# A change to a kernel

A Trainium2 kernel in Tile for eight cores. Each change is traced through the code before it is run; then its result is given, and at the end why.

## The inputs

From the reference program:

~~~python
kernel_name = 'mk_seq_preln_d1_jaxref_r4_b9e82a'
~~~

The reference program's inputs, by name, type and shape, before any split over the cores:

~~~text
L0_attn_qz: bfloat16 [4, 1024, 256]
L0_attn_ternary_factor_u: bfloat16 [1024, 256]
L0_attn_ternary_factor_v: bfloat16 [1024, 256]
L0_ffn_wq: bfloat16 [256, 256]
L0_ffn_wk: bfloat16 [256, 256]
L0_ffn_wv: bfloat16 [256, 256]
L0_ffn_wo: bfloat16 [256, 256]
L0_ffn_w1: bfloat16 [256, 1024]
L0_ffn_w2: bfloat16 [1024, 256]
L0_ffn_w3: bfloat16 [256, 1024]
L0_ffn_attn_norm_w: bfloat16 [256]
L0_ffn_ff_norm_w: bfloat16 [256]
L0_ffn_moe_norm_w: bfloat16 [256]
L0_ffn_router_w: bfloat16 [256, 8]
L0_ffn_ew1: bfloat16 [8, 256, 256]
L0_ffn_ew2: bfloat16 [8, 256, 256]
L0_ffn_ew3: bfloat16 [8, 256, 256]
~~~

## The kernel

This version passes the check below.

~~~python
import ml_dtypes
import numpy as np
import concourse.bass as bass
from concourse import mybir
from concourse.replica_groups import get_cc_xor_peer_info
BF = mybir.dt.bfloat16
F32 = mybir.dt.float32
ACTF = mybir.ActivationFunctionType
OP = mybir.AluOpType
AX = mybir.AxisListType
EPS = 1e-5
NEG = -30000.0
SAFE = (75.0 / (0.25 * 256.0 * 1.03)) ** 2
def input_shard_spec():
    return {
        "L0_attn_qz": (("core_a", "core_b"), None, None),
        "L0_attn_ternary_factor_u": ("hbm", None),
        "L0_attn_ternary_factor_v": ("hbm", None),
    }
def _tables():
    kc = np.zeros((128, 1024), np.float32)
    qc = np.zeros((2, 128, 512), np.float32)
    for i in range(4):
        kc[32 * i + 16, :] = 1.0
        for j in range(4):
            kc[32 * i + 17 + j, 512 + 128 * j : 512 + 128 * (j + 1)] = 1.0
            qc[0, 32 * i + 17 + j, 128 * j : 128 * (j + 1)] = NEG
    mask = np.where(np.arange(128)[None, :] > np.arange(128)[:, None], NEG, 0.0)
    b16 = ml_dtypes.bfloat16
    return kc, qc.astype(b16), mask.astype(b16)
def kernel(tc, ins, outs):
    nc = tc.nc
    out = outs[0]
    x = ins["L0_attn_qz"]
    kc_np, qc_np, mask_np = _tables()
    kc_d = nc.inline_tensor(kc_np[:, 512:1024].astype(ml_dtypes.bfloat16), name="kconst")
    kb_d = nc.inline_tensor(np.ascontiguousarray(kc_np[:, 0:1]), name="kbias")
    qc_d = nc.inline_tensor(qc_np, name="qconst")
    mk_d = nc.inline_tensor(mask_np, name="cmask")
    bones_np = np.kron(np.eye(4), np.ones((32, 32))).astype(np.float32)
    bo_d = nc.inline_tensor(bones_np, name="blockones")
    id_d = nc.inline_tensor(np.eye(128, dtype=np.float32), name="identf32")
    from contextlib import ExitStack
    with ExitStack() as es:
        sb = es.enter_context(tc.sbuf_pool(name="sb", bufs=1))
        wk = es.enter_context(tc.sbuf_pool(name="wk", bufs=4))
        ps_ctx = tc.psum_pool(name="ps", bufs=1)
        ps = ps_ctx.__enter__()
        def psF():
            return ps.tile([128, 1024], F32, name="F", tag="F", bufs=3)
        def psT():
            return ps.tile([128, 8, 128], BF, name="T", tag="F", bufs=3)
        def psT_f32():
            return ps.tile([128, 512], F32, name="Tf", tag="F", bufs=3)
        def psA():
            return ps.tile([128, 512], F32, name="A", tag="A", bufs=1)
        def psB():
            return ps.tile([128, 512], F32, name="B", tag="B", bufs=1)
        half = nc.sync.partition_id() % 2
        xl = sb.tile([128, 8, 256], BF, name="xl")
        xv = x[0].rearrange("(j two p) d -> two p j d", two=2, p=128)
        uf = sb.tile([128, 4, 256], BF, name="uf")
        vf = sb.tile([128, 4, 256], BF, name="vf")
        halfa = nc.scalar.partition_id() % 2
        nc.sync.dma_start(out=xl[:, 0:4, :], in_=xv[bass.ds(half, 1)].rearrange("o p j d -> (o p) j d"))
        xd = nc.scalar.dma_start(out=xl[:, 4:8, :], in_=xv[bass.ds(1 - halfa, 1)].rearrange("o p j d -> (o p) j d"))
        nc.sync.dma_start(out=uf[:], in_=ins["L0_attn_ternary_factor_u"].rearrange("(m p) d -> p m d", p=128))
        nc.scalar.dma_start(out=vf[:], in_=ins["L0_attn_ternary_factor_v"].rearrange("(m p) d -> p m d", p=128))
        recv = sb.tile([128, 8, 256], BF, name="recv")
        gath = sb.tile([128, 7, 4, 256], BF, name="gath")
        ident = sb.tile([128, 128], BF, name="ident")
        nc.vector.memset(ident[:], 0.0)
        nc.gpsimd.affine_select(out=ident[:], in_=ident[:], pattern=[[-1, 128]], compare_op=OP.not_equal,
                                fill=1.0, base=0, channel_multiplier=1)
        mhalf = sb.tile([128, 4], F32, name="mhalf")
        nc.vector.memset(mhalf[:], -0.5)
        def rsqrt(o, i, scale, n):
            nc.gpsimd.tensor_scalar(o, i, scale, EPS, OP.mult, OP.add)
            nc.gpsimd.tensor_tensor(o, o, mhalf[:, 0:n], OP.pow)
        def ln_stats(src, mv):
            st = wk.tile([128, 6], F32, name="bn")
            nc.vector.bn_stats(out=st[:], in_=src)
            nc.vector.bn_aggr(out=mv, in_=st[:])
        def busy(n, out, lhsT, rhs):
            for _ in range(n):
                nc.tensor.matmul(out, lhsT=lhsT, rhs=rhs, start=True, stop=True)
        fTt = sb.tile([128, 2, 2, 512], BF, name="fTt", tag="r12")
        fT = {"u": fTt[:, 0, :, :], "v": fTt[:, 1, :, :]}
        z = sb.tile([128, 8, 256], BF, name="z", tag="r4")
        mv1 = sb.tile([128, 8, 2], F32, name="mv1")
        rs1 = sb.tile([128, 8], F32, name="rs1")
        nm1 = sb.tile([128, 8], F32, name="nm1")
        zT = sb.tile([128, 2, 1024], BF, name="zT", tag="r5")
        table = sb.tile([128, 1], F32, name="table")
        every = {mybir.EngineType.PE, mybir.EngineType.Activation, mybir.EngineType.DVE, mybir.EngineType.Pool}
        with tc.manual_schedule(engines=every):
            nc.scalar.activation(table[:], mhalf[:, 0:1], ACTF.Sigmoid)
            Fw = psF()
            busy(38, Fw[:, 0:128], ident[:], ident[:])
            for nm, src in (("u", uf), ("v", vf)):
                tp = psT()
                for k in range(2):
                    for m in range(4):
                        nc.tensor.transpose(tp[:, 4 * k + m, :], src[:, m, k * 128 : (k + 1) * 128], ident[:])
                nc.scalar.copy(out=fT[nm], in_=tp[:].rearrange("p (k m) s -> p k (m s)", k=2))
            for hh in range(2):
                sl = slice(4 * hh, 4 * hh + 4)
                for i in range(4 * hh, 4 * hh + 4):
                    ln_stats(xl[:, i, :], mv1[:, i, :])
                rsqrt(rs1[:, sl], mv1[:, sl, 1], 1.0, 4)
            Fw = psF()
            busy(14, Fw[:, 0:128], ident[:], ident[:])
            tps = []
            for hh in range(2):
                sl = slice(4 * hh, 4 * hh + 4)
                nc.vector.scalar_tensor_tensor(out=nm1[:, sl], in0=mv1[:, sl, 0], scalar=-1.0, in1=rs1[:, sl],
                                               op0=OP.mult, op1=OP.mult)
                tp = psT()
                tps.append(tp)
                for i in range(4):
                    t = 4 * hh + i
                    if i % 2:
                        nc.scalar.activation(z[:, t, :], xl[:, t, :], ACTF.Identity, bias=nm1[:, t : t + 1],
                                             scale=rs1[:, t : t + 1])
                    else:
                        nc.vector.tensor_scalar(z[:, t, :], xl[:, t, :], mv1[:, t, 0:1], rs1[:, t : t + 1],
                                                OP.subtract, OP.mult)
                for i in range(4):
                    t = 4 * hh + i
                    for k in range(2):
                        nc.tensor.transpose(tp[:, 4 * k + i, :], z[:, t, k * 128 : (k + 1) * 128], ident[:])
            for hh in range(2):
                nc.vector.tensor_copy(zT[:, :, hh * 512 : (hh + 1) * 512],
                                      tps[hh][:].rearrange("p (k i) s -> p k (i s)", k=2))
        def late(ins_):
            tc.add_manual_dep(ins_.ins, xd.ins.name,
                              mybir.DependencyInfo(mybir.DependencyClass.Sync, mybir.DependencyReason.DATA),
                              reason="weights after the tokens")
        def wload(name, k, n, t=None):
            if t is None:
                t = sb.tile([128, k, n], BF, name="w_" + name)
            late(nc.sync.dma_start(out=t[:, :, :], in_=ins["L0_ffn_" + name].rearrange("(k p) n -> p k n", p=128)))
            return t
        wqk = sb.tile([128, 2, 2, 256], BF, name="wqk", tag="r14")
        wq_r = wload("wq", 2, 256, wqk[:, 0, :, :])
        wk_r = wload("wk", 2, 256, wqk[:, 1, :, :])
        wv = wload("wv", 2, 256)
        rw = wload("router_w", 2, 8)
        kc = sb.tile([128, 512], BF, name="kc")
        late(nc.sync.dma_start(out=kc[:], in_=kc_d[:]))
        kb = sb.tile([128, 1], F32, name="kb")
        late(nc.sync.dma_start(out=kb[:], in_=kb_d[:]))
        qc = sb.tile([128, 512], BF, name="qc")
        late(nc.sync.dma_start(out=qc[:], in_=qc_d[bass.ds(half, 1)].rearrange("o p q -> (o p) q")))
        cmask = sb.tile([128, 128], BF, name="cmask")
        late(nc.sync.dma_start(out=cmask[:], in_=mk_d[:]))
        bones = sb.tile([128, 128], F32, name="bones")
        late(nc.sync.dma_start(out=bones[:], in_=bo_d[:]))
        identf = sb.tile([128, 128], F32, name="identf")
        late(nc.sync.dma_start(out=identf[:], in_=id_d[:]))
        ew = {}
        for nm in ("ew1", "ew3", "ew2"):
            t = sb.tile([128, 8, 2, 256], BF, name=nm)
            late(nc.sync.dma_start(out=t[:], in_=ins["L0_ffn_" + nm].rearrange("e (k p) n -> p e k n", p=128)))
            ew[nm] = t
        wop = sb.tile([128, 4, 256], BF, name="wop")
        nc.gpsimd.memset(wop[:], 0.0)
        wo_v = ins["L0_ffn_wo"].rearrange("(g i d) n -> i d g n", g=4, i=4)
        for i in range(4):
            late(nc.sync.dma_start(out=wop[32 * i : 32 * i + 16, :, :], in_=wo_v[i]))
        nw = {}
        for nm in ("attn_norm_w", "ff_norm_w", "moe_norm_w"):
            t = sb.tile([128, 256], BF, name=nm)
            late(nc.sync.dma_start(out=t[:], in_=ins["L0_ffn_" + nm][:].partition_broadcast(128)))
            nw[nm] = t
        wqp = sb.tile([128, 2, 16, 32], BF, name="wqp")
        wkp = sb.tile([128, 2, 16, 32], BF, name="wkp")
        nc.gpsimd.memset(wqp[:], 0.0)
        nc.gpsimd.memset(wkp[:], 0.0)
        nc.gpsimd.tensor_copy(wqp[:, :, :, 0:16], wq_r.rearrange("p k (h d) -> p k h d", d=16))
        nc.gpsimd.tensor_copy(wkp[:, :, :, 0:16], wk_r.rearrange("p k (h d) -> p k h d", d=16))
        cnt = [0]
        def evict(o, i):
            cnt[0] += 1
            if cnt[0] % 2:
                nc.vector.tensor_copy(o, i)
            else:
                nc.scalar.copy(out=o, in_=i)
        UT = sb.tile([128, 4, 1024], BF, name="UT", tag="r1")
        VT = sb.tile([128, 4, 1024], BF, name="VT", tag="r2")
        Ut = sb.tile([128, 4, 8, 128], BF, name="Ut", tag="r3")
        Vt = sb.tile([128, 4, 8, 128], BF, name="Vt", tag="r9")
        def proj(dst, nm, hp, eng):
            F = psF()
            for n in range(2):
                for k in range(2):
                    nc.tensor.matmul(F[:, n * 512 : (n + 1) * 512], lhsT=fT[nm][:, k, hp * 128 : (hp + 1) * 128],
                                     rhs=zT[:, k, n * 512 : (n + 1) * 512], start=(k == 0), stop=(k == 1))
            if eng == "a":
                nc.scalar.copy(out=dst[:, hp, :], in_=F[:])
            else:
                nc.vector.tensor_copy(dst[:, hp, :], F[:])
        def projN(dst, nm, hp):
            F = psF()
            for t in range(8):
                for k in range(2):
                    nc.tensor.matmul(F[:, t * 128 : (t + 1) * 128], lhsT=zT[:, k, t * 128 : (t + 1) * 128],
                                     rhs=fT[nm][:, k, hp * 128 : (hp + 1) * 128], start=(k == 0), stop=(k == 1))
            nc.vector.tensor_copy(dst[:, hp, :, :].rearrange("p t r -> p (t r)"), F[:])
        def natT(dst, src, hp):
            nc.sync.dma_start_transpose(out=dst[:, hp, :, :], in_=src[:, hp, :])
        v1T = sb.tile([128, 4, 1024], BF, name="v1T", tag="r7")
        v2T = sb.tile([128, 4, 1024], BF, name="v2T", tag="r8")
        part1 = sb.tile([128, 1024], F32, name="part1", tag="r6")
        pairs = []
        for hp in range(4):
            for ti, th in enumerate((1, 0)):
                order = (0, 2, 4, 6) if ti == 0 else (4, 6, 0, 2)
                for pos, st in enumerate(order):
                    pairs.append((hp, th, st, ti, pos))
        live, sgT, acc = {}, {}, {}
        DIRECT = (6, 13, 20, 27, len(pairs) - 1)
        def do_F(p, j):
            hp, th, st, ti, pos = pairs[p]
            F = psF()
            for a in range(2):
                nc.tensor.matmul(F[:, a * 512 : (a + 1) * 512],
                                 lhsT=UT[a * 64 : (a + 1) * 64, hp, (st + j) * 128 : (st + j + 1) * 128],
                                 rhs=VT[a * 64 : (a + 1) * 64, hp, th * 512 : (th + 1) * 512],
                                 start=True, stop=True)
            if j == 0:
                live[p] = wk.tile([128, 2, 2, 512], BF, name="sg", tag="sg", bufs=4)
            sg = live[p]
            nc.scalar.activation(sg[:, j, :, :].rearrange("p a t -> p (a t)"), F[:], ACTF.Sigmoid, scale=1.0 / 1024.0)
            if j == 1 and p not in DIRECT:
                t = wk.tile([128, 2, 2, 4, 128], BF, name="sgT", tag="sgT", bufs=3)
                nc.sync.dma_start_transpose(out=t[:].rearrange("p u a c s -> p (u a c) s"),
                                            in_=sg[:].rearrange("p u a t -> p (u a t)"))
                sgT[p] = lambda a, tt: t[:, :, a, tt, :]
        def do_FT(p, j):
            hp, th, st, ti, pos = pairs[p]
            F = psF()
            for c in range(2):
                tt = 2 * j + c
                for a in range(2):
                    nc.tensor.matmul(F[:, a * 512 + c * 256 : a * 512 + (c + 1) * 256],
                                     lhsT=VT[a * 64 : (a + 1) * 64, hp, (th * 4 + tt) * 128 : (th * 4 + tt + 1) * 128],
                                     rhs=UT[a * 64 : (a + 1) * 64, hp, st * 128 : (st + 2) * 128],
                                     start=True, stop=True)
            if j == 0:
                t = wk.tile([128, 2, 2, 512], BF, name="sgD", tag="sgT", bufs=3)
                sgT[p] = lambda a, tt: t[:, tt // 2, a, (tt % 2) * 256 : (tt % 2) * 256 + 256]
                sgT[p, 0] = t
            nc.scalar.activation(sgT[p, 0][:, j, :, :].rearrange("p a n -> p (a n)"), F[:], ACTF.Sigmoid,
                                 scale=1.0 / 1024.0)
        def do_v2(p):
            hp, th, st, ti, pos = pairs[p]
            if pos == 0:
                acc["v2"] = psA()
            A = acc["v2"]
            for j in range(2):
                for a in range(2):
                    nc.tensor.matmul(A[a * 64 : (a + 1) * 64, :], lhsT=Ut[:, hp, st + j, a * 64 : a * 64 + 64],
                                     rhs=live[p][:, j, a, :], start=(pos == 0 and j == 0), stop=(pos == 3 and j == 1))
            if pos == 3:
                nc.vector.tensor_copy(v2T[:, hp, th * 512 : (th + 1) * 512], A[:])
        def do_v1(p):
            hp, th, st, ti, pos = pairs[p]
            if pos % 2 == 0:
                acc["v1"] = psB()
            B = acc["v1"]
            c = (pos % 2) * 256
            for tt in range(4):
                for a in range(2):
                    nc.tensor.matmul(B[a * 64 : (a + 1) * 64, c : c + 256],
                                     lhsT=Vt[:, hp, th * 4 + tt, a * 64 : a * 64 + 64],
                                     rhs=sgT[p](a, tt), start=(tt == 0), stop=(tt == 3))
            if pos % 2:
                c0 = (st // 4) * 512
                if ti == 0:
                    nc.vector.tensor_copy(part1[:, c0 : c0 + 512], B[:])
                else:
                    nc.vector.tensor_tensor(v1T[:, hp, c0 : c0 + 512], B[:], part1[:, c0 : c0 + 512], OP.add)
        Gs = sb.tile([128, 8, 256], BF, name="Gs", tag="r10")
        xg = sb.tile([128, 8, 256], F32, name="xg", tag="r11")
        xr = xg
        x2 = sb.tile([128, 8, 256], F32, name="x2", tag="r1")
        def do_G(t0):
            G = ps.tile([128, 2, 256], F32, name="G", tag="F", bufs=3)
            for i in range(2):
                n = 0
                for src, fac in ((v1T, uf), (v2T, vf)):
                    for hp in range(4):
                        nc.tensor.matmul(G[:, i, :], lhsT=src[:, hp, (t0 + i) * 128 : (t0 + i + 1) * 128],
                                         rhs=fac[:, hp, :], start=(n == 0), stop=(n == 7))
                        n += 1
            sl = slice(t0, t0 + 2)
            nc.scalar.activation(Gs[:, sl, :], G[:], ACTF.Copy, scale=1.0 / 1024.0)
            dst, addend = (x2, xr) if t0 < 4 else (xg, xl)
            nc.vector.scalar_tensor_tensor(out=dst[:, sl, :], in0=G[:], scalar=1.0 / 1024.0, in1=addend[:, sl, :],
                                           op0=OP.mult, op1=OP.add)
        def send(src_q):
            for arm in tc.SwitchCoreId([mybir.EngineType.Pool]):
                pr = get_cc_xor_peer_info(arm.logical, 1, node_id_4=arm.node_id_4)
                cc.remote_dma(recv[:, 4 * (1 - src_q) : 4 * (1 - src_q) + 4, :], Gs[:, 4 * src_q : 4 * src_q + 4, :],
                              remote_sem=cc.sems[src_q], pid=pr.peer_pid, routing_id=pr.peer_routing_id,
                              dma_engine_mask=pr.peer_dma_mask)
        flag = sb.tile([128, 1], mybir.dt.int32, name="flag")
        gsum = sb.tile([128, 4], F32, name="gsum")
        gmx = sb.tile([128, 1], F32, name="gmx")
        def bound(st):
            if st < 2:
                for g in (2 * st, 2 * st + 1):
                    gq = psT_f32()
                    for w, wt in enumerate((wqp, wkp)):
                        for k in range(2):
                            wg = wt[:, k, 4 * g : 4 * g + 4, :].rearrange("p h d -> p (h d)")
                            nc.tensor.matmul(gq[:, w * 128 : (w + 1) * 128], lhsT=wg, rhs=wg, start=(k == 0),
                                             stop=(k == 1))
                    gm = wk.tile([128, 128], F32, name="gm", tag="gm", bufs=2)
                    nc.vector.tensor_tensor(gm[:], gq[:, 0:128], bones[:], OP.mult)
                    nc.vector.tensor_tensor(gm[:], gm[:], gq[:, 128:256], OP.mult)
                    nc.vector.tensor_reduce(gsum[:, g : g + 1], gm[:], AX.X, OP.add)
            elif st == 2:
                gq = psT_f32()
                nc.tensor.matmul(gq[:, 0:4], lhsT=bones[:], rhs=gsum[:], start=True, stop=True)
                nc.vector.tensor_reduce(gmx[:], gq[:, 0:4], AX.X, OP.max)
            else:
                gq = psT_f32()
                nc.tensor.matmul(gq[0:1, 0:128], lhsT=gmx[:], rhs=identf[:], start=True, stop=True)
                nc.vector.tensor_reduce(gmx[0:1, :], gq[0:1, 0:128], AX.X, OP.max)
                nc.vector.tensor_scalar(gmx[0:1, :], gmx[0:1, :], SAFE, None, OP.is_le)
                nc.vector.tensor_scalar(flag[0:1, :], gmx[0:1, :], -1.0, 1.0, OP.mult, OP.add)
        LAG = 3
        NP = len(pairs)
        extra = {}
        for hp in range(1, 4):
            b0 = 8 * (hp - 1)
            extra[b0 + 2] = lambda hp=hp: proj(UT, "u", hp, "v")
            extra[b0 + 3] = lambda hp=hp: proj(VT, "v", hp, "v")
            if hp == 2:
                extra[b0 + 5] = lambda hp=hp: natT(Ut, UT, hp)
            else:
                extra[b0 + 5] = lambda hp=hp: projN(Ut, "u", hp)
            extra[b0 + 6] = lambda hp=hp: natT(Vt, VT, hp)
        for st, p in enumerate((25, 26, 27, 28)):
            extra[p] = lambda st=st: bound(st)
        with tc.manual_schedule(engines={mybir.EngineType.PE, mybir.EngineType.SP}):
            proj(UT, "u", 0, "v")
            proj(VT, "v", 0, "a")
            for p in range(NP + LAG):
                if p in DIRECT:
                    do_F(p, 0)
                    do_F(p, 1)
                    do_FT(p, 0)
                    do_FT(p, 1)
                elif p < NP:
                    do_F(p, 0)
                    do_F(p, 1)
                if p == 0:
                    projN(Ut, "u", 0)
                if p == 1:
                    projN(Vt, "v", 0)
                if p in extra:
                    extra[p]()
                if p == NP - 1:
                    warm = sb.tile([128, 1], BF, name="warm")
                    nc.scalar.activation(warm[:], live[p][:, 1, 1, 511:512], ACTF.Exp)
                if 1 <= p <= NP:
                    do_v2(p - 1)
                if p >= LAG:
                    do_v1(p - LAG)
                if p == NP:
                    do_G(4)
                if p == NP + 1:
                    do_G(6)
        w1 = wload("w1", 2, 1024)
        w3 = wload("w3", 2, 1024)
        w2 = wload("w2", 8, 256)
        cc = es.enter_context(
            tc.collective(replica_groups=[list(range(8))], shared_outs=[recv[:], gath[:]], sems=5)
        )
        unsafe = nc.values_load(flag[0:1, 0:1], engines=[mybir.EngineType.PE, mybir.EngineType.DVE],
                                min_val=0, max_val=1)
        send(1)
        cc.wait_inc(cc.sems[1], 16, acquire=[recv[:, 0:4, :]])
        for i in range(2):
            nc.vector.tensor_tensor(xr[:, 2 * i : 2 * i + 2, :], xl[:, 2 * i : 2 * i + 2, :],
                                    recv[:, 2 * i : 2 * i + 2, :], OP.add)
        with tc.manual_schedule(engines={mybir.EngineType.PE}):
            do_G(0)
            do_G(2)
        send(0)
        cc.wait_inc(cc.sems[0], 16, acquire=[recv[:, 4:8, :]])
        ps_ctx.__exit__(None, None, None)
        ps = es.enter_context(tc.psum_pool(name="ps2", bufs=1, reuse_waits="tile"))
        def psS():
            return ps.tile([128, 512], F32, name="S", tag="S", bufs=6)
        def psT():
            return ps.tile([128, 8, 128], BF, name="T", tag="S", bufs=6)
        def psA():
            return ps.tile([128, 512], F32, name="A", tag="A", bufs=1)
        def psB():
            return ps.tile([128, 512], F32, name="B", tag="B", bufs=1)
        z2 = sb.tile([128, 8, 256], BF, name="z2", tag="r4")
        z2f = sb.tile([128, 4, 256], F32, name="z2f", tag="r6")
        z2l = sb.tile([128, 4, 256], BF, name="z2l", tag="r13")
        mv2 = sb.tile([128, 8, 2], F32, name="mv2")
        rs2 = sb.tile([128, 8], F32, name="rs2")
        z2T = sb.tile([128, 2, 1024], BF, name="z2T", tag="r5")
        z2lT = sb.tile([128, 2, 512], BF, name="z2lT", tag="r14")
        KT = sb.tile([128, 4, 1024], BF, name="KT", tag="r2")
        QT = sb.tile([128, 4, 512], BF, name="QT", tag="r12")
        vp = sb.tile([128, 8, 16, 32], BF, name="vp", tag="r9")
        nc.gpsimd.memset(vp[:], 1.0)
        nm2 = sb.tile([128, 4], F32, name="nm2")
        zs = [0]
        def ln2_stats(t0):
            sl = slice(t0, t0 + 2)
            for t in (t0, t0 + 1):
                ln_stats(x2[:, t, :], mv2[:, t, :])
            rsqrt(rs2[:, sl], mv2[:, sl, 1], 1.0, 2)
        def ln2_z(t0):
            sl = slice(t0, t0 + 2)
            tp = psT()
            for i in range(2):
                t = t0 + i
                nc.vector.tensor_scalar(z2[:, t, :], x2[:, t, :], mv2[:, t, 0:1], rs2[:, t : t + 1],
                                        OP.subtract, OP.mult)
                for k in range(2):
                    nc.tensor.transpose(tp[:, 2 * k + i, :], z2[:, t, k * 128 : (k + 1) * 128], ident[:])
            if t0 < 4:
                nc.vector.scalar_tensor_tensor(out=nm2[:, sl], in0=mv2[:, sl, 0], scalar=-1.0, in1=rs2[:, sl],
                                               op0=OP.mult, op1=OP.mult)
            nc.vector.tensor_copy(z2T[:, :, t0 * 128 : (t0 + 2) * 128],
                                  tp[:, 0:4, :].rearrange("p (k i) s -> p k (i s)", k=2))
        def ln2_low(t0):
            sl = slice(t0, t0 + 2)
            for t in (t0, t0 + 1):
                nc.scalar.activation(z2f[:, t, :], x2[:, t, :], ACTF.Identity, bias=nm2[:, t : t + 1],
                                     scale=rs2[:, t : t + 1])
            nc.vector.tensor_tensor(z2l[:, sl, :], z2f[:, sl, :], z2[:, sl, :], OP.subtract)
        def ln2_peer(t0):
            sl = slice(t0, t0 + 2)
            nc.vector.tensor_tensor(x2[:, sl, :], xg[:, sl, :], recv[:, sl, :], OP.add)
            ln2_stats(t0)
            ln2_z(t0)
        def qproj():
            for g in range(4):
                F = psS()
                for k in range(2):
                    nc.tensor.matmul(F[:], lhsT=wqp[:, k, 4 * g : 4 * g + 4, :].rearrange("p h d -> p (h d)"),
                                     rhs=z2T[:, k, 0:512], start=(k == 0), stop=(k == 1))
                nc.vector.tensor_tensor(QT[:, g, :], F[:], qc[:], OP.add)
        def kproj(hh):
            for g in range(4):
                F = psS()
                for k in range(2):
                    nc.tensor.matmul(F[:], lhsT=wkp[:, k, 4 * g : 4 * g + 4, :].rearrange("p h d -> p (h d)"),
                                     rhs=z2T[:, k, hh * 512 : (hh + 1) * 512], start=(k == 0), stop=(k == 1))
                if hh == 0:
                    nc.scalar.activation(KT[:, g, 0:512], F[:], ACTF.Identity, bias=kb[:])
                else:
                    nc.vector.tensor_tensor(KT[:, g, 512:1024], F[:], kc[:], OP.add)
        def vproj(t0):
            F = psS()
            for i in range(2):
                for k in range(2):
                    nc.tensor.matmul(F[:, i * 256 : (i + 1) * 256], lhsT=z2T[:, k, (t0 + i) * 128 : (t0 + i + 1) * 128],
                                     rhs=wv[:, k, :], start=(k == 0), stop=(k == 1))
            nc.scalar.copy(out=vp[:, t0 : t0 + 2, :, 0:16], in_=F[:].rearrange("p (i h d) -> p i h d", i=2, d=16))
        def lowT():
            tp = psT()
            for k in range(2):
                for i in range(4):
                    nc.tensor.transpose(tp[:, 4 * k + i, :], z2l[:, i, k * 128 : (k + 1) * 128], ident[:])
            nc.vector.tensor_copy(z2lT[:], tp[:].rearrange("p (k i) s -> p k (i s)", k=2))
        gbc = sb.tile([128, 8, 512], BF, name="gbc", tag="r8")
        gateb = sb.tile([128, 4, 8], BF, name="gateb")
        def router():
            lg = psS()
            for i in range(4):
                n = 0
                for src in (z2T, z2lT):
                    for k in range(2):
                        nc.tensor.matmul(lg[:, i * 8 : (i + 1) * 8], lhsT=src[:, k, i * 128 : (i + 1) * 128], rhs=rw[:, k, :],
                                         start=(n == 0), stop=(n == 3))
                        n += 1
            lgv = lg[:, 0:32].rearrange("p (i e) -> p i e", e=8)
            lmax = sb.tile([128, 4], F32, name="lmax")
            nc.vector.tensor_reduce(lmax[:], lgv, AX.X, OP.max)
            ev = sb.tile([128, 4, 8], F32, name="ev")
            nc.vector.tensor_tensor(ev[:], lgv, lmax[:].unsqueeze(2).to_broadcast([128, 4, 8]), OP.subtract)
            nc.scalar.activation(ev[:], ev[:], ACTF.Exp)
            esum = sb.tile([128, 4], F32, name="esum")
            nc.vector.tensor_reduce(esum[:], ev[:], AX.X, OP.add)
            nc.vector.reciprocal(esum[:], esum[:])
            top = sb.tile([128, 4, 8], F32, name="top")
            rep = sb.tile([128, 4, 8], F32, name="rep")
            for i in range(4):
                nc.vector.max(out=top[:, i, :], in_=ev[:, i, :])
            nc.vector.memset(top[:, :, 2:8], -5.0)
            for i in range(4):
                nc.vector.match_replace(out=rep[:, i, :], in_to_replace=top[:, i, :], in_values=ev[:, i, :], imm_value=0.0)
            gate = sb.tile([128, 4, 8], F32, name="gate")
            nc.vector.tensor_tensor(gate[:], ev[:], rep[:], OP.subtract)
            nc.vector.tensor_tensor(gateb[:], gate[:], esum[:].unsqueeze(2).to_broadcast([128, 4, 8]), OP.mult)
        def gates(es_):
            for e in es_:
                gp = psS()
                for i in range(4):
                    nc.tensor.matmul(gp[:, i * 128 : (i + 1) * 128], lhsT=gateb[:, i, e : e + 1].to_broadcast([128, 128]),
                                     rhs=ident[:], start=True, stop=True)
                nc.scalar.activation(gbc[:, e, :], gp[:], ACTF.Copy, scale=0.5)
        def row_maxima():
            mx = wk.tile([128, 4, 2, 16], F32, name="mx", tag="mx", bufs=1)
            mpad = wk.tile([128, 16, 32], BF, name="mpad", tag="mpad", bufs=1)
            nc.vector.memset(mpad[:], 0.0)
            for j in range(4):
                n = (j + 1) * 128
                for h in range(16):
                    g, i = h // 4, h % 4
                    for w in range(2):
                        F = psS()
                        nc.tensor.matmul(F[:, 0:n], lhsT=QT[32 * i : 32 * i + 32, g, j * 128 : (j + 1) * 128],
                                         rhs=KT[32 * i : 32 * i + 32, g, w * 512 : w * 512 + n],
                                         start=True, stop=(w == 1), tile_position=(32 * i, 0))
                        if w == 0:
                            nc.tensor.matmul(F[:, j * 128 : n], lhsT=ident[:], rhs=cmask[:], start=False, stop=True,
                                             skip_group_check=True)
                        nc.vector.tensor_reduce(mx[:, j, w, h : h + 1], F[:, 0:n], AX.X, OP.max)
                nc.vector.tensor_tensor(mx[:, j, 0, :], mx[:, j, 0, :], mx[:, j, 1, :], OP.max)
                nc.vector.tensor_scalar(mpad[:, :, 16], mx[:, j, 0, :], -1.0, None, OP.mult)
                tp = psT()
                for g in range(4):
                    nc.tensor.transpose(tp[:, g, :], mpad[:, 4 * g : 4 * g + 4, :].rearrange("p h d -> p (h d)"), ident[:])
                nc.vector.tensor_tensor(QT[:, :, j * 128 : (j + 1) * 128], QT[:, :, j * 128 : (j + 1) * 128],
                                        tp[:, 0:4, :], OP.add)
        oT = sb.tile([128, 4, 512], BF, name="oT", tag="r10")
        pvs, Ps = {}, {}
        def att_S(st):
            hf, g, j = st
            q0 = 256 * hf
            lo = max(128 * j, q0)
            n = q0 + 256 - lo
            F = [psS() for _ in range(4)]
            for w in range(2):
                kt = 4 * w + j
                for i in range(4):
                    nc.tensor.matmul(F[i][:, w * 256 : w * 256 + n],
                                     lhsT=KT[32 * i : 32 * i + 32, g, kt * 128 : (kt + 1) * 128],
                                     rhs=QT[32 * i : 32 * i + 32, g, lo : lo + n],
                                     start=True, stop=True, tile_position=(32 * i, 0))
            P = wk.tile([128, 4, 2, 256], BF, name="P", tag="sg", bufs=4)
            for i in range(4):
                nc.scalar.activation(P[:, i, :, 0:n], F[i][:].rearrange("p (w n) -> p w n", w=2)[:, :, 0:n],
                                     ACTF.Exp, scale=0.25)
            if lo == 128 * j:
                nc.gpsimd.affine_select(out=P[:, :, 0, 0:128], in_=P[:, :, 0, 0:128],
                                        pattern=[[0, 4], [1, 128]], compare_op=OP.is_ge, fill=0.0,
                                        base=0, channel_multiplier=-1)
            Ps[st] = P
        def att_PV(st):
            hf, g, j = st
            q0 = 256 * hf
            lo = max(128 * j, q0)
            n = q0 + 256 - lo
            if j == 0:
                pvs[0] = psA()
            pv, P = pvs[0], Ps.pop(st)
            for w in (1, 0):
                kt = 4 * w + j
                for i in range(4):
                    nc.tensor.matmul(pv[32 * i : 32 * i + 32, lo - q0 : 256], lhsT=vp[:, kt, 4 * g + i, :],
                                     rhs=P[:, i, w, 0:n], start=(j == 0 and w == 1), stop=True,
                                     tile_position=(0, 32 * i), skip_group_check=True)
            if j == 2 * hf + 1:
                pT = wk.tile([128, 8, 32], F32, name="pT", tag="pT", bufs=2)
                nc.vector.transpose(pT[:].rearrange("p c r -> p (c r)"), pv[:, 0:256])
                rc = wk.tile([128, 8], F32, name="rc", tag="rc", bufs=2)
                nc.vector.reciprocal(rc[:], pT[:, :, 16])
                oN = wk.tile([128, 8, 32], BF, name="oN", tag="oN", bufs=2)
                nc.vector.tensor_tensor(oN[:], pT[:], rc[:].unsqueeze(2).to_broadcast([128, 8, 32]), OP.mult)
                nc.vector.transpose(oT[:, g, q0 : q0 + 256], oN[:].rearrange("p c r -> p (c r)"))
        def rms_scale(src):
            junk = wk.tile([128, 256], BF, name="junk", tag="junk", bufs=2)
            ss = wk.tile([128, 1], F32, name="ss", tag="ss", bufs=4)
            nc.scalar.activation(junk[:], src, ACTF.Square, accum_out=ss[:])
            rs = wk.tile([128, 1], F32, name="rs", tag="rs", bufs=4)
            rsqrt(rs[:], ss[:], 1.0 / 256.0, 1)
            return rs
        def glu(wa, wb, rhs, dst):
            H = [psS(), psS()]
            for w, wt in enumerate((wa, wb)):
                for m in range(2):
                    for k in range(2):
                        nc.tensor.matmul(H[w][:, m * 256 : (m + 1) * 256], lhsT=wt(k, m), rhs=rhs(k),
                                         start=(k == 0), stop=(k == 1))
            th_ = wk.tile([128, 2, 256], BF, name="th_", tag="th_", bufs=2)
            nc.scalar.activation(th_[:].rearrange("p m n -> p (m n)"), H[0][:], ACTF.Tanh, scale=0.5)
            am = wk.tile([128, 2, 256], BF, name="am", tag="am", bufs=2)
            hv = [h[:].rearrange("p (m n) -> p m n", m=2) for h in H]
            nc.vector.scalar_tensor_tensor(out=am[:], in0=th_[:], scalar=1.0, in1=hv[0], op0=OP.add, op1=OP.mult)
            nc.vector.tensor_tensor(dst, am[:], hv[1], OP.mult)
        base = sb.tile([128, 4, 256], F32, name="base", tag="r11")
        hfl = sb.tile([128, 4, 256], F32, name="hfl", tag="r7")
        hb = sb.tile([128, 4, 256], BF, name="hb", tag="r13")
        hT = sb.tile([128, 2, 512], BF, name="hT", tag="r14")
        fg = sb.tile([128, 8, 512], BF, name="fg", tag="r3")
        ob = sb.tile([128, 4, 256], BF, name="ob")
        ggs, g2s, mos = {}, {}, {}
        def exp_H(hf, e):
            q0 = 256 * hf
            gg = wk.tile([128, 2, 256], BF, name="gg", tag="gg", bufs=3)
            glu(lambda k, m: ew["ew1"][:, e, k, m * 128 : (m + 1) * 128],
                lambda k, m: ew["ew3"][:, e, k, m * 128 : (m + 1) * 128],
                lambda k: z2T[:, k, q0 : q0 + 256], gg[:])
            ggs[hf, e] = gg
        def exp_G(hf, e):
            q0 = 256 * hf
            gg = ggs.pop((hf, e))
            g2 = wk.tile([128, 2, 256], BF, name="g2", tag="g2", bufs=3)
            nc.gpsimd.tensor_tensor(g2[:], gg[:], gbc[:, e : e + 1, q0 : q0 + 256].to_broadcast([128, 2, 256]), OP.mult)
            g2s[hf, e] = g2
        def exp_O(hf, e):
            if e == 0:
                mos[0] = psB()
            mo, g2 = mos[0], g2s.pop((hf, e))
            for m in range(2):
                for i in range(2):
                    nc.tensor.matmul(mo[:, i * 256 : (i + 1) * 256], lhsT=g2[:, m, i * 128 : (i + 1) * 128],
                                     rhs=ew["ew2"][:, e, m, :], start=(e == 0 and m == 0 and i == 0),
                                     stop=(e == 7 and m == 1), skip_group_check=True)
            if e == 7:
                ms = wk.tile([128, 2, 256], F32, name="ms", tag="ms", bufs=1)
                nc.vector.tensor_copy(ms[:].rearrange("p i n -> p (i n)"), mo[:])
                for i in range(2):
                    t = 2 * hf + i
                    rs = rms_scale(ms[:, i, :])
                    nc.vector.scalar_tensor_tensor(out=base[:, t, :], in0=ms[:, i, :], scalar=rs[:],
                                                   in1=nw["moe_norm_w"][:], op0=OP.mult, op1=OP.mult)
                    nc.gpsimd.tensor_tensor(base[:, t, :], base[:, t, :], x2[:, t, :], OP.add)
        def dense_a(hf):
            q0 = 256 * hf
            for i in range(2):
                t = 2 * hf + i
                ao = psS()
                for g in range(4):
                    nc.tensor.matmul(ao[:, 0:256], lhsT=oT[:, g, t * 128 : (t + 1) * 128],
                                     rhs=wop[:, g, :], start=(g == 0), stop=(g == 3))
                rs = rms_scale(ao[:, 0:256])
                tm = wk.tile([128, 256], F32, name="tm", tag="tm", bufs=2)
                nc.vector.scalar_tensor_tensor(out=tm[:], in0=ao[:, 0:256], scalar=rs[:],
                                               in1=nw["attn_norm_w"][:], op0=OP.mult, op1=OP.mult)
                nc.vector.tensor_tensor(hb[:, t, :], tm[:], z2f[:, t, :], OP.add)
                nc.gpsimd.tensor_tensor(hfl[:, t, :], tm[:], z2f[:, t, :], OP.add)
                nc.gpsimd.tensor_tensor(base[:, t, :], base[:, t, :], hfl[:, t, :], OP.add)
        def dense_t(hf):
            q0 = 256 * hf
            tp = psT()
            for i in range(2):
                for k in range(2):
                    nc.tensor.transpose(tp[:, 2 * k + i, :], hb[:, 2 * hf + i, k * 128 : (k + 1) * 128], ident[:])
            nc.vector.tensor_copy(hT[:, :, q0 : q0 + 256], tp[:, 0:4, :].rearrange("p (k i) s -> p k (i s)", k=2))
        def dense_h(hf, u):
            q0 = 256 * hf
            glu(lambda k, m: w1[:, k, (2 * u + m) * 128 : (2 * u + m + 1) * 128],
                lambda k, m: w3[:, k, (2 * u + m) * 128 : (2 * u + m + 1) * 128],
                lambda k: hT[:, k, q0 : q0 + 256], fg[:, 2 * u : 2 * u + 2, q0 : q0 + 256])
        def dense_o(hf, i):
            fo = psS()
            t = 2 * hf + i
            for m in range(8):
                nc.tensor.matmul(fo[:, 0:256], lhsT=fg[:, m, t * 128 : (t + 1) * 128],
                                 rhs=w2[:, m, :], start=(m == 0), stop=(m == 7))
            rs = wk.tile([128, 1], F32, name="rs", tag="rs", bufs=4)
            junk = wk.tile([128, 256], BF, name="junk", tag="junk", bufs=2)
            ss = wk.tile([128, 1], F32, name="ss", tag="ss", bufs=4)
            nc.scalar.activation(junk[:], fo[:, 0:256], ACTF.Square, scale=0.5, accum_out=ss[:])
            rsqrt(rs[:], ss[:], 1.0 / 256.0, 1)
            tm = wk.tile([128, 256], F32, name="tm", tag="tm", bufs=2)
            nc.vector.scalar_tensor_tensor(out=tm[:], in0=fo[:, 0:256], scalar=rs[:],
                                           in1=ffh[:], op0=OP.mult, op1=OP.mult)
            nc.vector.tensor_tensor(ob[:, t, :], tm[:], base[:, t, :], OP.add)
        ffh = sb.tile([128, 256], F32, name="ffh")
        nc.gpsimd.tensor_scalar(ffh[:], nw["ff_norm_w"][:], 0.5, None, OP.mult)
        ov = out.rearrange("b (j two p) d -> b two p j d", two=2, p=128)
        def gather(hf, a, b, q):
            sl = slice(2 * hf + a, 2 * hf + b)
            sem = cc.sems[2 + q]
            for arm in tc.SwitchCoreId([mybir.EngineType.Pool]):
                r = arm.logical % 8
                if r:
                    pr = get_cc_xor_peer_info(arm.logical, r, node_id_4=arm.node_id_4)
                    cc.remote_dma(gath[:, r - 1, sl, :], ob[:, sl, :], remote_sem=sem, pid=pr.peer_pid,
                                  routing_id=pr.peer_routing_id, dma_engine_mask=pr.peer_dma_mask)
                else:
                    n = sum(get_cc_xor_peer_info(arm.logical, q, node_id_4=arm.node_id_4).peer_dma_mask.bit_count()
                            for q in range(1, 8))
                    cc.wait_inc(sem, n, acquire=[gath[:, :, sl, :]])
        ex = [(hf, e) for hf in (1, 0) for e in range(8)]
        done = [0]
        def expert_unit():
            n = done[0]
            done[0] += 1
            if 2 <= n <= 17:
                exp_O(*ex[n - 2])
            if n < 16:
                exp_H(*ex[n])
                exp_G(*ex[n])
        pe = {mybir.EngineType.PE}
        with tc.manual_schedule(engines={mybir.EngineType.PE, mybir.EngineType.DVE}):
            ln2_stats(0)
            ln2_stats(2)
            Fw = psS()
            busy(24, Fw[:], ident[:], wv[:].rearrange("p k n -> p (k n)"))
            ln2_z(0)
            ln2_z(2)
            ln2_low(0)
            qproj()
            ln2_low(2)
        with tc.manual_schedule(engines=pe):
            kproj(0)
            exp_H(1, 0)
            lowT()
            router()
            vproj(0)
            vproj(2)
            exp_H(1, 1)
            done[0] = 2
            gates(range(0, 4))
            exp_G(1, 0)
            exp_G(1, 1)
            expert_unit()
            gates(range(4, 8))
            expert_unit()
            ln2_peer(4)
            expert_unit()
            ln2_peer(6)
            expert_unit()
            kproj(1)
            vproj(4)
            vproj(6)
            expert_unit()
        with tc.If(unsafe):
            row_maxima()
        steps1 = [(1, g, j) for g in range(4) for j in range(4)]
        steps0 = [(0, g, j) for g in range(4) for j in range(2)]
        with tc.manual_schedule(engines=pe):
            for n, st in enumerate(steps1):
                att_S(st)
                if n % 4 != 3 or n == 3:
                    if done[0] < 18:
                        expert_unit()
                if n:
                    att_PV(steps1[n - 1])
            att_S(steps0[0])
            att_PV(steps1[-1])
            att_S(steps0[1])
            dense_a(1)
            att_PV(steps0[0])
            att_S(steps0[2])
            att_PV(steps0[1])
            dense_t(1)
            for n in range(3, 7):
                att_S(steps0[n])
                dense_h(1, n - 3)
                att_PV(steps0[n - 1])
            att_S(steps0[7])
            dense_o(1, 0)
            att_PV(steps0[6])
            dense_o(1, 1)
            att_PV(steps0[7])
        gather(1, 0, 2, 0)
        with tc.manual_schedule(engines=pe):
            dense_a(0)
            dense_t(0)
            for u in range(4):
                dense_h(0, u)
            dense_o(0, 0)
        gather(0, 0, 1, 1)
        with tc.manual_schedule(engines=pe):
            dense_o(0, 1)
        gather(0, 1, 2, 2)
        is0 = nc.sync.partition_id() == 0
        with tc.If(is0):
            for sl in (slice(2, 4), slice(0, 1), slice(1, 2)):
                nc.sync.dma_start(out=ov[0, 0][:, sl, :], in_=ob[:, sl, :])
                for r in range(1, 8):
                    nc.sync.dma_start(out=ov[r // 2, r % 2][:, sl, :], in_=gath[:, r - 1, sl, :])
~~~

## The check

Each version is built for the chip and then run in the instruction-level simulator with its race detector on. The run must end, and the outputs must be finite and agree with the reference within bounds. A version can fail by a data race, a semaphore race, a deadlock, NaN or inf, wrong values, a read of memory that it has not written, or a refusal by the build. The simulator fills memory that was never written with NaN and refuses most reads of bytes that still belong to an earlier tile. Tile gives a tile its slot at its first write; tiles of one tag take their slots in the order in which the code first writes them, while other ready work may be reordered; a deadlock over slots is found when the kernel is built.

## Change 1, to the kernel above

~~~diff
--- before.py
+++ after.py
@@ -158,11 +158,6 @@
         late(nc.sync.dma_start(out=bones[:], in_=bo_d[:]))
         identf = sb.tile([128, 128], F32, name="identf")
         late(nc.sync.dma_start(out=identf[:], in_=id_d[:]))
-        ew = {}
-        for nm in ("ew1", "ew3", "ew2"):
-            t = sb.tile([128, 8, 2, 256], BF, name=nm)
-            late(nc.sync.dma_start(out=t[:], in_=ins["L0_ffn_" + nm].rearrange("e (k p) n -> p e k n", p=128)))
-            ew[nm] = t
         wop = sb.tile([128, 4, 256], BF, name="wop")
         nc.gpsimd.memset(wop[:], 0.0)
         wo_v = ins["L0_ffn_wo"].rearrange("(g i d) n -> i d g n", g=4, i=4)
@@ -218,7 +213,7 @@
                 order = (0, 2, 4, 6) if ti == 0 else (4, 6, 0, 2)
                 for pos, st in enumerate(order):
                     pairs.append((hp, th, st, ti, pos))
-        live, sgT, acc = {}, {}, {}
+        live, sgT, acc, quad = {}, {}, {}, {}
         DIRECT = (6, 13, 20, 27, len(pairs) - 1)
         def do_F(p, j):
             hp, th, st, ti, pos = pairs[p]
@@ -229,13 +224,15 @@
                                  rhs=VT[a * 64 : (a + 1) * 64, hp, th * 512 : (th + 1) * 512],
                                  start=True, stop=True)
             if j == 0:
-                live[p] = wk.tile([128, 2, 2, 512], BF, name="sg", tag="sg", bufs=4)
+                if p % 2 == 0:
+                    quad[0] = sb.tile([128, 2, 2, 2, 512], BF, name="sg", tag="e%d" % (p // 2 % 3))
+                live[p] = quad[0][:, p % 2]
             sg = live[p]
-            nc.scalar.activation(sg[:, j, :, :].rearrange("p a t -> p (a t)"), F[:], ACTF.Sigmoid, scale=1.0 / 1024.0)
+            nc.scalar.activation(sg[:, j].rearrange("p a t -> p (a t)"), F[:], ACTF.Sigmoid, scale=1.0 / 1024.0)
             if j == 1 and p not in DIRECT:
-                t = wk.tile([128, 2, 2, 4, 128], BF, name="sgT", tag="sgT", bufs=3)
+                t = wk.tile([128, 2, 2, 4, 128], BF, name="sgT", tag="sgT", bufs=5)
                 nc.sync.dma_start_transpose(out=t[:].rearrange("p u a c s -> p (u a c) s"),
-                                            in_=sg[:].rearrange("p u a t -> p (u a t)"))
+                                            in_=sg.rearrange("p u a t -> p (u a t)"))
                 sgT[p] = lambda a, tt: t[:, :, a, tt, :]
         def do_FT(p, j):
             hp, th, st, ti, pos = pairs[p]
@@ -248,7 +245,7 @@
                                      rhs=UT[a * 64 : (a + 1) * 64, hp, st * 128 : (st + 2) * 128],
                                      start=True, stop=True)
             if j == 0:
-                t = wk.tile([128, 2, 2, 512], BF, name="sgD", tag="sgT", bufs=3)
+                t = wk.tile([128, 2, 2, 512], BF, name="sgD", tag="sgT", bufs=5)
                 sgT[p] = lambda a, tt: t[:, tt // 2, a, (tt % 2) * 256 : (tt % 2) * 256 + 256]
                 sgT[p, 0] = t
             nc.scalar.activation(sgT[p, 0][:, j, :, :].rearrange("p a n -> p (a n)"), F[:], ACTF.Sigmoid,
@@ -331,7 +328,7 @@
                 nc.vector.tensor_reduce(gmx[0:1, :], gq[0:1, 0:128], AX.X, OP.max)
                 nc.vector.tensor_scalar(gmx[0:1, :], gmx[0:1, :], SAFE, None, OP.is_le)
                 nc.vector.tensor_scalar(flag[0:1, :], gmx[0:1, :], -1.0, 1.0, OP.mult, OP.add)
-        LAG = 3
+        LAG = 4
         NP = len(pairs)
         extra = {}
         for hp in range(1, 4):
@@ -374,6 +371,13 @@
                     do_G(4)
                 if p == NP + 1:
                     do_G(6)
+        ew = {}
+        for n, nm in enumerate(("ew1", "ew3", "ew2")):
+            t = sb.tile([128, 8, 2, 256], BF, name=nm, tag="e%d" % n)
+            for e4 in range(2):
+                nc.sync.dma_start(out=t[:, 4 * e4 : 4 * e4 + 4], in_=ins["L0_ffn_" + nm][4 * e4 : 4 * e4 + 4].rearrange(
+                    "e (k p) n -> p e k n", p=128))
+            ew[nm] = t
         w1 = wload("w1", 2, 1024)
         w3 = wload("w3", 2, 1024)
         w2 = wload("w2", 8, 256)
@@ -551,7 +555,7 @@
                                      lhsT=KT[32 * i : 32 * i + 32, g, kt * 128 : (kt + 1) * 128],
                                      rhs=QT[32 * i : 32 * i + 32, g, lo : lo + n],
                                      start=True, stop=True, tile_position=(32 * i, 0))
-            P = wk.tile([128, 4, 2, 256], BF, name="P", tag="sg", bufs=4)
+            P = wk.tile([128, 4, 2, 256], BF, name="P", tag="sgT", bufs=5)
             for i in range(4):
                 nc.scalar.activation(P[:, i, :, 0:n], F[i][:].rearrange("p (w n) -> p w n", w=2)[:, :, 0:n],
                                      ACTF.Exp, scale=0.25)
~~~

### Trace

1. The diff, hunk by hunk.
 - The early `ew` loads go. They were three 8 KiB tiles, each load carrying a `late` dependency.
 - `quad` is added. Sigmoid tiles now come two pairs at a time from `sb` (bufs=1) under tags `e0`, `e1`, `e2`, and `live[p]` is a view of half a tile.
 - The `sgT` tag goes from 3 to 5 slots, in `do_F` and `do_FT`.
 - `LAG` goes from 3 to 4.
 - The `ew` tiles are created after the pair loop on tags `e0..e2`, in two DMAs each, without `late`.
 - `P` moves from tag `sg` to tag `sgT`, bufs=5.

2. Space per partition. Before: `ew` 3 × 8 KiB, `sg` 4 × 4 KiB, `sgT` 3 × 4 KiB, in all 52 KiB. After: `e*` 3 × 8 KiB and `sgT` 5 × 4 KiB, in all 44 KiB. The total falls by 8 KiB, so there is no space fault.

3. Shapes of the new views. `quad[0]` is [128, 2, 2, 2, 512], and `quad[0][:, p % 2]` is [128, 2, 2, 512] with a contiguous 2048-element run. `sg[:, j]` is [128, 2, 512] and flattens to 1024, matching `F[:]`. The transpose source `sg.rearrange("p u a t -> p (u a t)")` is [128, 2048] bf16, as before. `live[p][:, j, a, :]` is [128, 512], and `live[p][:, 1, 1, 511:512]` for `warm` is [128, 1]. All indexing is legal.

4. Do the `e` slots block PE? Pairs 0,1 take e0; 2,3 e1; 4,5 e2; 6,7 e0 again. The first sigmoid of pair 6 needs the readers of pairs 0 and 1 done: `do_v2(0)` and `do_v2(1)` stand at iterations 1 and 2, and their transposes are earlier on SP. In the middle, pair 12 needs pairs 6 and 7, whose last reader `do_v2(7)` is at iteration 8. Last, pair 30 (15 % 3 = 0) needs pairs 24 and 25, read by iteration 26. Every release stands earlier in PE order than the sigmoid that needs it, so no cycle arises.

5. `sgT` slots with the longer lag. At iteration p the tile for pair p is written before `do_v1(p - 4)`. Tiles p-4 to p are then live, which is five, and there are five slots. The slot of pair p-5 was freed by `do_v1(p - 5)` at iteration p-1. For the direct pair 6, `do_FT` writes `sgD` in the slot of pair 1, read at iteration 5. This is looser than the old 3 slots with lag 3.

6. The `ew` loads on reused slots. The final holders are pairs 30,31 on e0, 26,27 on e1 and 28,29 on e2. The last reader is `do_v2(31)` at iteration 32. The DMAs are coded after the loop and Tile orders them behind those readers. Each half is `t[:, 4*e4 : 4*e4+4]`, so e4 = 0 and 1 write experts 0–3 and 4–7, all 8, before `exp_H` reads them. The dropped `late` only postponed weights behind the token load; no other data rode on that edge.

7. `P` on `sgT`: 4·2·256 bf16 is 4 KiB, the same as a slot. At most two `P` tiles are open, since `att_PV(steps1[n - 1])` follows `att_S` of step n. All `sgT` pair tiles have been read by the end of the pair loop. That closes the tag.

8. Who else depended on `LAG`? The loop runs `range(NP + LAG)` with NP = 32, so p now reaches 35, and `do_v1(p - LAG)` reaches pair 31 at p = 35. All pairs are handled. But `do_G(4)` is still fixed by `if p == NP`, and `do_G(6)` by `if p == NP + 1`. Is `v1T` complete for them?

9. `do_G(4)` reads `v1T[:, hp, 512:640]` and `[640:768]` for hp = 0..3. Those columns are written in `do_v1` by the `ti == 1` branch, at odd `pos`, with `c0 = (st // 4) * 512`. For ti = 1 the order is (4, 6, 0, 2), so pos 1 has st = 6 and c0 = 512. For hp = 3 this is pair 3·8 + 4 + 1 = 29.

10. With LAG = 3, `do_v1(29)` ran at p = 32, just before `do_G(4)` in the same iteration: exactly in time. With LAG = 4, iteration 32 runs `do_v1(28)`, which is pos 0 and only fills `B[:, 0:256]`, then `do_G(4)`. `do_v1(29)` comes at p = 33. So at `do_G(4)` nothing has written `v1T[:, 3, 512:1024]`.

11. Could an earlier write cover those bytes? `v1T` has tag `r7`, whose only other tile is `hfl`, used much later. Earlier pairs write other `hp` planes; for hp = 3 only pair 29 writes columns 512:1024. The ti = 0 pass goes to `part1`. Could Tile move the read behind the write? The read precedes the write in the code, so it records a write-after-read and keeps `do_G(4)` first; PE is also under `manual_schedule`. The hp = 3 matmul therefore takes never-written bytes as `lhsT`, which the simulator holds as NaN.

12. `do_G(6)` at p = 33 follows `do_v1(29)`, so columns 768:1024 are in place. `do_G(0)` and `do_G(2)` come after the loop and see pair 31. Only `do_G(4)` is hit.

13. Weighing: the slot and space changes hold. The one fault is certain on every schedule: `do_G(4)` reads `v1T[:, 3, 512:768]` an iteration before its only writer. The expected failure is the read of unwritten memory.

Verdict before the run: it reads memory that it has not written, or goes out of bounds (chance of passing: 3 in 100).

### Result

The version read memory that it had not written, or went out of bounds.

~~~text
concourse.bass_interp.WorkerFailure: Worker process crashed during simulation: 1 (exit code 1), 2 (exit code 1), 3 (exit code 1), 4 (exit code 1), 5 (exit code 1), 6 (exit code 1), 7 (exit code 1), 8 (exit code 1)
Worker 1 raised RuntimeError: Attempt to read data for sbuf tensor v1T_307 (id: 47) accessed memory that's uninitialized
(The other workers' errors are in this exception's `raised`, and on stderr.)
~~~

## Trying a fix

Trace steps 8 to 11 found this fault. The message's `v1T_307` is the `v1T` tile, read by `do_G(4)` at p = 32 before `do_v1(29)` fills its hp = 3 columns at p = 33. The repair has to restore that distance; moving both `do_G` calls keeps `LAG = 4`.

~~~diff
--- before.py
+++ after.py
@@ -368,7 +368,7 @@
                 if p >= LAG:
                     do_v1(p - LAG)
-                if p == NP:
+                if p == NP + LAG - 3:
                     do_G(4)
-                if p == NP + 1:
+                if p == NP + LAG - 2:
                     do_G(6)
         ew = {}
~~~

`do_G(4)` now follows `do_v1(29)` at p = 33, and `do_G(6)` stands at p = 34, inside a loop that ends at 35. The `v2T` columns they read come from `do_v2(27)` at the latest, long before. No tile or byte is added, and `do_v1(31)` still precedes `do_G(0)`. What remains is a fault in the new `e` or `sgT` slots that the early crash hid; the counts of the trace speak against one. Chance of passing: 90 in 100.

The patched version passed the check.

The run confirms that the patched version passes in the simulator, with the longer lag and the new slots kept; it was not run on a chip. The patch cures the fault, and each of these two `do_G` calls now stands one iteration later in the code. Moving `do_G(6)` as well keeps the spacing but was not needed: at `NP + 1` it already stood behind `do_v1(29)`. No run tested either line alone.

## Why change 1 failed

The rule comes from the code's order: a read traced before its only writer gets no dependency on it, and the later write is ordered behind the read. Before the change, `LAG = 3` put `do_v1(29)` just ahead of `do_G(4)` in the same iteration, with no margin. A chip would be harmed too (not run): SBUF would hold leftover bytes there, and the sums for those tokens would be wrong.

The trace in hindsight. Steps 8 to 11 decided it, and they hold. Step 5's "looser than the old 3 slots with lag 3" is true, though given without a count: in the old code's order tile p came before `do_v1(p - 3)`, so four tiles, p-3 to p, stood against 3 slots, while the new code has five slots for five tiles. The first run confirms the tensor; the patched version, which leaves the slots alone, settles the doubts on `e0` to `e2`, `sgT` and `P` for the simulator.

To carry over. When a software-pipeline lag constant changes, recompute every consumer placed at a fixed iteration, such as `if p == NP:`, against the iteration in which its last producer now runs.
